# A change to a kernel

A Trainium2 kernel in Tile. Each change is traced through the code before it is run; then its result is given, and at the end why.

## The inputs

From the reference program:

~~~python
kernel_name = 'mk_conv_preact_d2_conv_nchw512_2547f3'
~~~

The reference program's inputs, by name, type and shape:

~~~text
x: float32 [4, 512, 64, 64]
L0_conv_norm_g: float32 [512]
L0_conv_norm_b: float32 [512]
L0_conv_in_proj_w: float32 [512, 128]
L0_conv_conv_w: float32 [256, 4]
L0_conv_conv_b: float32 [256]
L0_conv_x_proj_w: float32 [40, 256]
L0_conv_dt_proj_w: float32 [256, 8]
L0_conv_dt_proj_b: float32 [256]
L0_conv_A_log: float32 [256, 16]
L0_conv_D_param: float32 [256]
L0_conv_out_proj_w: float32 [128, 256]
L0_conv_proj_w: float32 [512, 512]
L0_conv_proj_b: float32 [512]
L0_conv_skip_scale: float32 [1]
L1_conv_w_qkv: float32 [1536, 512]
L1_conv_b_qkv: float32 [1536]
L1_conv_w_out: float32 [512, 512]
L1_conv_b_out: float32 [512]
~~~

## The kernel

This version passes the check below.

~~~python
from contextlib import ExitStack
import concourse.bass as bass
import concourse.tile as tile
from concourse import mybir
from concourse.masks import make_identity
from concourse._compat import with_exitstack
F32 = mybir.dt.float32
BF16 = mybir.dt.bfloat16
AF = mybir.ActivationFunctionType
ALU = mybir.AluOpType
AX = mybir.AxisListType
P = 128
T = 512
NST = 16
NTAP = 4
RANK = 8
GROUP = 16
HEAD = 64
@with_exitstack
def kernel_body(
    ctx: ExitStack,
    tc: tile.TileContext,
    x: bass.AP,
    norm_g: bass.AP,
    norm_b: bass.AP,
    in_w: bass.AP,
    conv_w: bass.AP,
    conv_b: bass.AP,
    xp_w: bass.AP,
    dt_w: bass.AP,
    dt_b: bass.AP,
    a_log: bass.AP,
    d_par: bass.AP,
    op_w: bass.AP,
    proj_w: bass.AP,
    proj_b: bass.AP,
    skip: bass.AP,
    wqk: bass.AP,
    wv: bass.AP,
    b_qkv: bass.AP,
    w_out: bass.AP,
    b_out: bass.AP,
    out: bass.AP,
):
    nc = tc.nc
    B, C, L = x.shape
    NC = C // P
    NT = L // T
    DI = conv_b.shape[0]
    NH = DI // P
    SUB = T // P
    LANE = 32
    CUT = T - T // 4
    BLK = 32
    KS = P // BLK
    NQ = NST // KS
    NJ = P // BLK
    const = ctx.enter_context(tc.tile_pool(name="const", bufs=1))
    small = ctx.enter_context(tc.tile_pool(name="small", bufs=2))
    wk = ctx.enter_context(tc.tile_pool(name="wk", bufs=2))
    LEAD = 2
    dram = ctx.enter_context(tc.tile_pool(name="dram", bufs=2, space=bass.MemoryType.DRAM))
    ps_y = ctx.enter_context(tc.tile_pool(name="ps_y", bufs=1, space=bass.MemoryType.PSUM))
    ps_c = ctx.enter_context(tc.tile_pool(name="ps_c", bufs=1, space=bass.MemoryType.PSUM))
    ps_d = ctx.enter_context(tc.tile_pool(name="ps_d", bufs=LEAD, space=bass.MemoryType.PSUM))
    ps_w = ctx.enter_context(tc.tile_pool(name="ps_w", bufs=4, space=bass.MemoryType.PSUM))
    held, now, due = [0], [None], []
    def work_bank(name, behind=1):
        held[0] += behind
        return ps_w.tile([P, T], F32, tag="w", name=name)
    def free(n=1):
        held[0] -= n
    def later(n, what):
        done = []
        def both():
            what()
            done.append(True)
        if now[0] is None:
            both()
        else:
            due.append((now[0] + n, both))
        return done
    def until(*done):
        while not all(done):
            yield "wait"
    def pause(n):
        return until(later(n, lambda: None))
    def room(when="wait"):
        while now[0] is not None and held[0] >= limit[0]:
            yield when
    limit, norming = [0], []
    def cols(v, b):
        return v[b].rearrange("(c p) l -> p c l", p=P)
    def mm(out_, lhsT, rhs, abreast=1, **how):
        work["mm"] += (0.25 if rhs.dtype == BF16 else 1.0) * rhs.shape[-1] / T / abreast
        nc.tensor.matmul(out_, lhsT, rhs, **how)
    work = {"mm": 0.0}
    def no_tile(spare=0):
        return now[0] is not None and held_x[0] + spare >= TILES
    def new_tile(name):
        held_x[0] += 1
        return wk.tile([P, NC, T], F32, tag="x", name=name, bufs=TILES)
    def load_now(src, name):
        xt = new_tile(name)
        nc.sync.dma_start(xt, src)
        return xt
    def load(src, name):
        while no_tile():
            yield "wait"
        return load_now(src, name)
    TILES = 3
    held_x = [0]
    def free_x():
        held_x[0] -= 1
    def load_x(b, t, why):
        return load(cols(x, b)[:, :, t * T : (t + 1) * T], f"x{why}_{b}_{t}")
    ident = const.tile([P, P], F32, tag="ident", name="ident")
    make_identity(nc, ident)
    ones = const.tile([P, LANE], F32, tag="ones", name="ones")
    nc.vector.memset(ones, 1.0)
    mean = const.tile([P, 1], F32, tag="mean", name="mean")
    nc.vector.memset(mean, 0.0)
    for i in range(NC):
        nc.vector.memset(mean[i * LANE : i * LANE + 1, :], 1.0 / C)
    grp = const.tile([P, P // GROUP, GROUP], F32, tag="grp", name="grp")
    nc.gpsimd.memset(grp, 1.0 / GROUP)
    nc.gpsimd.affine_select(
        out=grp, in_=grp, compare_op=ALU.is_ge, fill=0.0, base=0,
        pattern=[[-GROUP, P // GROUP], [0, GROUP]], channel_multiplier=1,
    )
    nc.gpsimd.affine_select(
        out=grp, in_=grp, compare_op=ALU.is_ge, fill=0.0, base=GROUP - 1,
        pattern=[[GROUP, P // GROUP], [0, GROUP]], channel_multiplier=-1,
    )
    grp = grp.rearrange("p g i -> p (g i)")
    sel = const.tile([P, NQ, KS, BLK], BF16, tag="sel", name="sel")
    nc.vector.memset(sel, 0.0)
    for i in range(1, 4):
        r = slice(i * LANE, (i + 1) * LANE)
        nc.vector.tensor_copy(
            sel[r].rearrange("p q k i -> p (q k) i"),
            ident[r, i * LANE : i * LANE + NST].unsqueeze(2).to_broadcast([LANE, NST, BLK]),
        )
    sel = sel.rearrange("p q k i -> p q (k i)")
    minus = const.tile([P, P], BF16, tag="minus", name="minus")
    nc.vector.memset(minus, 0.0)
    nc.vector.tensor_scalar(minus[2 * LANE :, :], ident[2 * LANE :, :], -1.0, None, ALU.mult)
    fold = const.tile([P, BLK], F32, tag="fold", name="fold")
    for k in range(KS):
        r = slice(k * BLK, (k + 1) * BLK)
        nc.vector.tensor_copy(fold[r, :], ident[r, r])
    eps = const.tile([P, 1], F32, tag="eps", name="eps")
    nc.vector.memset(eps, 1e-5)
    mhalf = const.tile([P, NC], F32, tag="mhalf", name="mhalf")
    nc.vector.memset(mhalf, -0.5)
    def column(v, n, name):
        t = const.tile([P, n], F32, tag=name, name=name)
        nc.scalar.dma_start(t, v.rearrange("(c p) -> p c", p=P))
        return t
    def rows(v, t, queue=nc.scalar):
        queue.dma_start(t, v.rearrange("(c p) f -> p c f", p=P))
        return t
    def const_rows(v, name):
        return rows(v, const.tile([P, v.shape[0] // P, v.shape[1]], F32, tag=name, name=name))
    w_cv = const.tile([P, NTAP, DI], F32, tag="w_cv", name="w_cv")
    w_x = wk.tile([P, DI], F32, tag="bx", name="w_x", bufs=3)
    nc.scalar.dma_start(w_x, in_w[:, 0:DI])
    conv_bc = wk.tile([P, NTAP, DI], F32, tag="h", name="conv_bc", bufs=2)
    nc.scalar.dma_start(conv_bc, conv_w.partition_broadcast(P))
    nc.vector.tensor_tensor(w_cv, conv_bc, w_x.unsqueeze(1).to_broadcast([P, NTAP, DI]), ALU.mult)
    w_z = const.tile([P, DI], F32, tag="w_z", name="w_z")
    nc.scalar.dma_start(w_z, in_w[:, DI : 2 * DI])
    cb = column(conv_b, NH, "cb")
    w_xp = const.tile([P, NH, P], F32, tag="w_xp", name="w_xp")
    nc.vector.memset(w_xp, 0.0)
    for i in range(1, 4):
        nc.scalar.dma_start(
            w_xp[:, :, i * LANE : i * LANE + NST],
            xp_w[:, RANK + NST : RANK + 2 * NST].rearrange("(c p) f -> p c f", p=P),
        )
    nc.scalar.dma_start(
        w_xp[:, :, 0 : RANK + NST],
        xp_w[:, 0 : RANK + NST].rearrange("(c p) f -> p c f", p=P),
    )
    nc.scalar.dma_start(
        w_xp[:, :, LANE + NST : LANE + NST + RANK], xp_w[:, 0:RANK].rearrange("(c p) f -> p c f", p=P)
    )
    w_dt = const.tile([NH * LANE, P], F32, tag="w_dt", name="w_dt")
    nc.vector.memset(w_dt, 0.0)
    for e in range(NH):
        r = e * (LANE + NST)
        nc.scalar.dma_start(w_dt[r : r + RANK, :], dt_w[:, e * P : (e + 1) * P])
    dtb = column(dt_b, NH, "dtb")
    dpar = column(d_par, NH, "dpar")
    dg = const.tile([P, NH, P], F32, tag="dg", name="dg")
    for e in range(NH):
        nc.vector.tensor_scalar(dg[:, e, :], ident, dpar[:, e : e + 1], None, ALU.mult)
    g_sb = column(norm_g, NC, "g_sb")
    b_sb = column(norm_b, NC, "b_sb")
    skd = ident
    a_sb = rows(a_log, wk.tile([P, NH, NST], F32, tag="sq", name="a_sb", bufs=4))
    w_op = const_rows(op_w, "w_op")
    sk = const.tile([P, 1], F32, tag="sk", name="sk")
    nc.scalar.dma_start(sk, skip.partition_broadcast(P))
    w_pr = const_rows(proj_w, "w_pr")
    pb = column(proj_b, NC, "pb")
    w_qk = const_rows(wqk, "w_qk")
    bqk = const.tile([P, 2 * C], BF16, tag="bqk", name="bqk")
    b_all = wk.tile([P, 2 * C], F32, tag="bx", name="b_all", bufs=3)
    nc.scalar.dma_start(b_all, b_qkv[0 : 2 * C].partition_broadcast(P))
    bv = column(b_qkv[2 * C : 3 * C], NC, "bv")
    bo = column(b_out, NC, "bo")
    nc.vector.tensor_copy(bqk, b_all)
    for i in (2, 3):
        r = slice(i * LANE, P)
        nc.vector.tensor_tensor(b_all[r, :], b_all[r, :], bqk[r, :], ALU.subtract)
        nc.vector.tensor_copy(bqk[r, :], b_all[r, :])
    a_k = wk.tile([P, NH, KS, NQ], F32, tag="sq", name="a_k", bufs=4)
    nc.scalar.activation(a_k, a_sb.rearrange("p e (q k) -> p e k q", k=KS), AF.Exp)
    nc.vector.tensor_scalar(a_k, a_k, -1.0, None, ALU.mult)
    a_t = const.tile([P, NH, NJ, NQ], F32, tag="a_t", name="a_t")
    for k in range(KS):
        for j in range(NJ):
            nc.sync.dma_start(
                a_t[k * BLK : (k + 1) * BLK, :, j, :], a_k[j * BLK : (j + 1) * BLK, :, k, :]
            )
    nc.vector.tensor_scalar(skd, ident, sk, None, ALU.mult)
    for o in range(NC):
        pw = work_bank(f"pw_{o}")
        for c in range(NC):
            mm(
                pw[:, 0:1], w_pr[:, c, o * P : (o + 1) * P], b_sb[:, c : c + 1],
                start=(c == 0), stop=(c == NC - 1),
            )
        nc.vector.tensor_tensor(pb[:, o : o + 1], pb[:, o : o + 1], pw[:, 0:1], ALU.add)
    for c in range(NC):
        nc.vector.tensor_scalar(w_pr[:, c, :], w_pr[:, c, :], g_sb[:, c : c + 1], None, ALU.mult)
    def stats_tile(name):
        return small.tile([P, NC, NT, 6], F32, tag="stats", name=name)
    def stats_end(stats, name):
        mv = small.tile([P, NC, 2], F32, tag="mv", name=f"mv_{name}")
        for c in range(NC):
            nc.vector.bn_aggr(mv[:, c, :], stats[:, c, :, :].rearrange("p t s -> p (t s)"))
        cm = small.tile([P, NC], F32, tag="cm", name=f"cm_{name}")
        nc.vector.tensor_copy(cm, mv[:, :, 0])
        pm = work_bank(f"pm_{name}")
        mm(pm[:, 0:NC], grp, cm, start=True, stop=True)
        gm = small.tile([P, NC], F32, tag="gm", name=f"gm_{name}")
        nc.vector.tensor_copy(gm, pm[:, 0:NC])
        dev = small.tile([P, NC], F32, tag="dev", name=f"dev_{name}")
        nc.vector.tensor_tensor(dev, cm, gm, ALU.subtract)
        nc.vector.tensor_tensor(dev, dev, dev, ALU.mult)
        nc.vector.tensor_tensor(dev, dev, mv[:, :, 1], ALU.add)
        pv = work_bank(f"pv_{name}")
        mm(pv[:, 0:NC], grp, dev, start=True, stop=True)
        gr = small.tile([P, NC], F32, tag="gr", name=f"gr_{name}", bufs=4)
        nc.vector.tensor_scalar(gr, pv[:, 0:NC], 1e-5, None, ALU.add)
        free(2)
        nc.gpsimd.tensor_tensor(gr, gr, mhalf, ALU.pow)
        off = small.tile([P, NC], F32, tag="off", name=f"off_{name}", bufs=4)
        ngm = small.tile([P, NC], F32, tag="ngm", name=f"ngm_{name}", bufs=4)
        nc.vector.tensor_scalar(ngm, gm, -1.0, None, ALU.mult)
        nc.vector.tensor_tensor(off, ngm, gr, ALU.mult)
        return gr, off, ngm
    def group_norm(dst, xt, norm):
        gr, off, _ = norm
        for c in range(NC):
            nc.scalar.activation(
                dst[:, c, :], xt[:, c, :], AF.Identity,
                bias=off[:, c : c + 1], scale=gr[:, c : c + 1],
            )
            if c == 1:
                yield "free"
        yield
    def bc(v, n):
        return v.unsqueeze(1).to_broadcast([P, n, v.shape[-1]])
    def layer_norm(v, name, gained):
        def means(parts, what, when):
            yield from room()
            sums = work_bank(f"{what}_sums_{name}")
            for c in range(NC):
                mm(
                    sums[c * LANE : (c + 1) * LANE, :], ones, parts[c],
                    start=True, stop=True, abreast=NC,
                )
            got = wk.tile([P, T], F32, tag="sq", name=f"{what}_got_{name}", bufs=4)
            def take():
                nc.scalar.copy(got, sums)
                free()
            copied = later(2, take)
            yield
            yield from until(copied)
            yield when
            yield from room(when)
            bank = work_bank(f"{what}_{name}")
            mm(bank, mean.to_broadcast([P, P]), got, start=True, stop=True)
            return bank
        while norming:
            yield "wait"
        norming.append(name)
        mu = yield from means([v[:, c, :] for c in range(NC)], "mu", "one ahead")
        yield "wide"
        nc.vector.tensor_tensor(v, v, bc(mu, NC), ALU.subtract)
        free()
        yield "free"
        sqs = []
        for c in range(NC):
            sqs.append(wk.tile([P, T], F32, tag="sq", name=f"sq_{name}_{c}", bufs=4))
            nc.scalar.activation(sqs[c], v[:, c, :], AF.Square)
            if c == 1:
                yield "free"
        var = yield from means(sqs, "var", "two ahead")
        rs = wk.tile([P, T], F32, tag="sq", name=f"rs_{name}", bufs=4)
        def root():
            nc.scalar.activation(rs, var, AF.Ln, bias=eps)
            nc.scalar.activation(var, rs, AF.Exp, scale=-0.5)
        rooted = later(2, root)
        yield
        yield from until(rooted)
        yield "wide"
        nc.vector.tensor_tensor(v, v, bc(var, NC), ALU.mult)
        free()
        norming.clear()
        yield
        if gained:
            for c in range(NC):
                nc.scalar.activation(
                    v[:, c, :], v[:, c, :], AF.Identity,
                    bias=b_sb[:, c : c + 1], scale=g_sb[:, c : c + 1],
                )
                if c % 2:
                    yield "free"
    def normed(xn, pad, prev_pad, b, t, norm):
        body = xn[:, :, NTAP - 1 : NTAP - 1 + T]
        nc.sync.dma_start(body, cols(x, b)[:, :, t * T : (t + 1) * T])
        yield "free"
        if prev_pad is None:
            nc.gpsimd.memset(xn[:, :, 0 : NTAP - 1], 0.0)
        else:
            nc.gpsimd.tensor_copy(xn[:, :, 0 : NTAP - 1], prev_pad)
        yield from group_norm(body, body, norm)
        yield from layer_norm(body, f"a_{b}_{t}", True)
        nc.gpsimd.tensor_copy(pad, xn[:, :, T : T + NTAP - 1])
    def projected(ym, stats, x1, b, t):
        nm = f"{b}_{t}"
        yield from layer_norm(ym, f"b_{nm}", False)
        while no_tile():
            yield "wait"
        xt = new_tile(f"xr_{nm}")
        taken = []
        def take(o, pp):
            nc.scalar.activation(xt[:, o, :], pp, AF.Identity, bias=pb[:, o : o + 1])
            free()
        for o in range(NC):
            yield from room()
            pp = work_bank(f"pp_{nm}_{o}")
            for c in range(NC):
                mm(
                    pp, w_pr[:, c, o * P : (o + 1) * P], ym[:, c, :],
                    start=(c == 0), stop=(c == NC - 1),
                )
                if c == 1:
                    yield "more"
            taken.append(later(2, lambda o=o, pp=pp: take(o, pp)))
            yield
        yield from until(*taken)
        nc.gpsimd.dma_start(xt, cols(x, b)[:, :, t * T : (t + 1) * T], accum_op=ALU.add)
        yield from pause(4)
        for o in range(NC):
            nc.vector.bn_stats(stats[:, o, t, :], xt[:, o, :])
            if o % 2:
                yield
        nc.sync.dma_start(x1, xt)
        later(2, free_x)
    def inputs(f, xn, c, nm):
        xz = f["xz"] = wk.tile([P, 2, NH, T], F32, tag="xz", name=f"xz_{nm}", bufs=3)
        pc = [None] * NH
        def taps(e, ks):
            for k in ks:
                mm(
                    pc[e], w_cv[:, k, e * P : (e + 1) * P], xn[:, c, k : k + T],
                    start=(k == 0), stop=(k == NTAP - 1),
                )
        def take(e):
            nc.scalar.activation(xz[:, 0, e, :], pc[e], AF.Identity, bias=cb[:, e : e + 1])
        for e in range(NH):
            pc[e] = work_bank(f"pc_{nm}_{e}", 0)
            taps(e, range(NTAP // 2))
            yield
            taps(e, range(NTAP // 2, NTAP))
            later(2, lambda e=e: take(e))
            yield
        for e in range(NH):
            pz = work_bank(f"pz_{nm}_{e}", 0)
            mm(
                pz, w_z[:, e * P : (e + 1) * P], xn[:, c, NTAP - 1 : NTAP - 1 + T],
                start=True, stop=True,
            )
            later(2, lambda e=e, pz=pz: nc.scalar.copy(xz[:, 1, e, :], pz))
            yield
    def time_banks(f, nm):
        f["pt"] = [work_bank(f"pt_{nm}_{e}", 0) for e in range(NH)]
        for e in range(NH):
            r = slice(e * LANE, (e + 1) * LANE)
            mm(f["pt"][e], w_dt[r, :], f["dtr"][r, :], start=True, stop=True, abreast=NH)
    def time_steps(f, nm):
        for e in range(NH):
            nc.scalar.activation(
                f["both"][:, 0, e, :], f["pt"][e], AF.Softplus, bias=dtb[:, e : e + 1]
            )
    def to_rows(f, v, nm):
        if v:
            nc.gpsimd.tensor_tensor(f["both"][:, 1], f["both"][:, 0], f["xz"][:, 0], ALU.mult)
        d_rows = dram.tile([P, NH, T], F32, tag=f"d_rows{v}", name=f"d_rows{v}_{nm}")
        nc.sync.dma_start(d_rows, f["both"][:, v])
        f["d_rows", v] = d_rows
    def spread(f, e, nm):
        d = wk.tile([P, 2, NJ, T], F32, tag="d_all", name=f"d_all_{nm}_{e}")
        for v in range(2):
            src = f["d_rows", v].rearrange("(j i) e t -> i e j t", i=BLK)[:, e]
            for k in range(KS):
                nc.sync.dma_start(d[k * BLK : (k + 1) * BLK, v], src)
        f["d_all", e] = d
    def mixers(f, nm):
        pd = work_bank(f"pd_{nm}", 0)
        for e in range(NH):
            mm(pd, w_xp[:, e, :], f["xz"][:, 0, e, :], start=(e == 0), stop=(e == NH - 1))
        yield
        f["both"] = wk.tile([P, 2, NH, T], F32, tag="dt", name=f"dt_{nm}", bufs=1)
        dtr = f["dtr"] = f["both"][0 : 2 * LANE, 1, NH - 1, :]
        nc.scalar.copy(dtr, pd[0 : 2 * LANE, :])
        b_rows = f["b_rows"] = dram.tile([NST, T], F32, tag="b_rows", name=f"b_rows_{nm}", bufs=3)
        nc.sync.dma_start(b_rows, dtr[RANK : RANK + NST, :])
        c_rows = f["c_rows"] = dram.tile(
            [NST, T - CUT], F32, tag="c_rows", name=f"c_rows_{nm}", bufs=3
        )
        nc.sync.dma_start(c_rows, dtr[LANE : LANE + NST, CUT:])
        parts = f["parts"] = wk.tile([P, CUT], BF16, tag="parts", name=f"parts_{nm}", bufs=3)
        nc.scalar.copy(parts, pd[:, :CUT])
        for i in (2, 3):
            yield
            mm(pd[:, :CUT], minus, parts, start=False, stop=True, skip_group_check=True)
            yield
            nc.scalar.copy(parts[i * LANE :, :], pd[i * LANE :, :CUT])
    JJ = NJ // 2
    SLOTS = NH * NQ * JJ
    AWAY = (2, 10)
    BEHIND = [s + 1 for s in AWAY]
    def place(g):
        n, r = divmod(g, SLOTS)
        e, r = divmod(r, NQ * JJ)
        return n, e, *divmod(r, JJ)
    b_all, c_all, c_sb, dAs, bxs, hs, ys = {}, {}, {}, {}, {}, {}, {}
    def for_states(dst, rows_, q):
        for k in range(KS):
            nc.sync.dma_start(
                dst[k * BLK : (k + 1) * BLK, :], rows_[q * KS + k, :].partition_broadcast(BLK)
            )
    def b_row(g):
        n, e, q, _ = place(g)
        b_all[g // JJ] = wk.tile([P, T], F32, tag="b_all", name=f"b_all_{g}", bufs=3)
        for_states(b_all[g // JJ], fs[n]["b_rows"], q)
    def c_tail(g):
        n, e, q, _ = place(g)
        c_sb[g // JJ] = wk.tile([P, T - CUT], F32, tag="c_sb", name=f"c_sb_{g}", bufs=2)
        for_states(c_sb[g // JJ], fs[n]["c_rows"], q)
    def c_row(g):
        n, e, q, _ = place(g)
        got = ps_c.tile([P, CUT], F32, tag="c", name=f"c_all_{g}")
        mm(got, sel[:, q, :], fs[n]["parts"], start=True, stop=True)
        c_all[g // JJ] = got
    def decay(k):
        n, e, q, jj = place(k // 2)
        j = jj * 2 + k % 2
        dAs[k] = ps_d.tile([P, T], F32, tag="dA", name=f"dA_{k}")
        nc.scalar.activation(
            dAs[k], fs[n]["d_all", e][:, 0, j, :], AF.Exp, scale=a_t[:, e, j, q : q + 1]
        )
    def drive(g):
        n, e, q, jj = place(g)
        bxs[g] = wk.tile([P, 2, T], F32, tag="bx", name=f"bx_{g}", bufs=3)
        nc.gpsimd.tensor_tensor(
            bxs[g], fs[n]["d_all", e][:, 1, jj * 2 : jj * 2 + 2, :], bc(b_all[g // JJ], 2), ALU.mult
        )
    def slot(g, last, after):
        n, e, q, jj = place(g)
        b, t, c = steps[n]
        if g + 2 < last:
            drive(g + 2)
        if jj == 0:
            if g + 3 * JJ < last:
                b_row(g + 3 * JJ)
            hs[g // JJ] = wk.tile([P, NJ, T], F32, tag="h", name=f"h_{g}", bufs=2)
        elif g + 1 < last:
            c_tail(g + 1)
        h = hs[g // JJ]
        for i in range(2):
            j = jj * 2 + i
            nc.vector.tensor_tensor_scan(
                h[:, j, :], dAs.pop(2 * g + i), bxs[g][:, i, :],
                0.0 if t == 0 else st[:, c, e, q, j : j + 1], ALU.mult, ALU.add,
            )
            if 2 * g + i + LEAD < 2 * last:
                decay(2 * g + i + LEAD)
            if i == 0 and g and (g - 1) % SLOTS not in BEHIND:
                product(g - 1, last)
        del bxs[g]
        if jj == JJ - 1:
            nc.gpsimd.tensor_copy(st[:, c, e, q, :], h[:, :, T - 1])
            nc.gpsimd.tensor_tensor(
                h[:, :, CUT:], h[:, :, CUT:], bc(c_sb.pop(g // JJ), NJ), ALU.mult
            )
        if g % SLOTS in BEHIND:
            product(g, last)
        after()
    def product(g, last):
        _, _, _, jj = place(g)
        own = hs[g // JJ][:, jj * 2 : jj * 2 + 2, :CUT]
        nc.vector.tensor_tensor(own, own, bc(c_all[g // JJ], 2), ALU.mult)
        if jj == JJ - 1:
            if g + 1 < last:
                c_row(g + 1)
            fold_states(g)
    def fold_states(g):
        n, e, q, _ = place(g)
        if q == 0:
            ys[n, e] = ps_y.tile([P, T], F32, tag="y", name=f"y_{n}_{e}")
            mm(ys[n, e], dg[:, e, :], fs[n]["xz"][:, 0, e, :], start=True, stop=False)
        h = hs.pop(g // JJ)
        for j in range(NJ):
            mm(
                ys[n, e][j * BLK : (j + 1) * BLK, :], fold, h[:, j, :],
                start=False, stop=(q == NQ - 1), abreast=NJ,
            )
    def take_y(f, n, e):
        nc.scalar.copy(f["xz"][:, 0, e, :], ys.pop((n, e)))
    def gate(f, e):
        nc.gpsimd.tensor_tensor(
            f["xz"][:, 1, e, :], f["xz"][:, 1, e, :], f["xz"][:, 0, e, :], ALU.mult
        )
    def out_proj(f, xn, c, nm):
        po = f["po"] = work_bank(f"po_{nm}", 0)
        mm(po, skd, xn[:, c, NTAP - 1 : NTAP - 1 + T], start=True, stop=False)
        for e in range(NH):
            mm(po, w_op[:, e, :], f["xz"][:, 1, e, :], start=False, stop=(e == NH - 1))
    def with_skip(f, xn, c):
        nc.scalar.copy(xn[:, c, NTAP - 1 : NTAP - 1 + T], f["po"])
    def stats0(stats, b):
        for t in range(NT):
            xt = yield from load_x(b, t, "s")
            yield
            for c in range(NC):
                nc.vector.bn_stats(stats[:, c, t, :], xt[:, c, :])
                if c == NC - 1:
                    later(1, free_x)
                if c % 2:
                    yield "wait" if c == NC - 1 else None
    def attention(b, x1s, stats):
        both = wk.tile([P, NC, C], F32, tag="m3", name=f"kq_{b}", bufs=1)
        kq = both[:, 0, 0 : C // 2].rearrange("p (c d) -> p c d", c=NC)
        tiles = {}
        def fetch(t, why, spare=1):
            if t < NT and t not in tiles and not no_tile(spare):
                x1 = load_now(x1s[t], f"x{why}_{b}_{t}")
                tiles[t] = x1, pause(2)
        def fetched(t, why):
            fetch(t, why)
            while t not in tiles:
                yield "wait"
                fetch(t, why, 0)
            x1, landing = tiles.pop(t)
            yield from landing
            return x1
        qk, ready = {}, {}
        def relu(i, pq):
            nc.scalar.activation(qk[i], pq, AF.Relu)
            free()
        def add(pk, first):
            if first:
                nc.vector.tensor_copy(kq, pk)
            else:
                nc.vector.tensor_tensor(kq, pk, kq, ALU.add)
            free()
        def sums(v):
            yield from until(ready.pop(2 * v), ready.pop(2 * v + 1))
            yield from room()
            q, k = qk.pop(2 * v), qk.pop(2 * v + 1)
            pk = work_bank(f"pk_{b}_{v}")[:, 0 : C // 2].rearrange("p (c d) -> p c d", c=NC)
            for p in range(NC):
                for i in range(P // HEAD):
                    r = slice(p * P + i * HEAD, p * P + (i + 1) * HEAD)
                    mm(
                        pk[i * HEAD : (i + 1) * HEAD, p, :], q[:, r], k[:, r],
                        start=(p == 0), stop=(p == NC - 1), skip_group_check=True,
                    )
            return later(2, lambda: add(pk, v == 0))
        fetch(0, "a")
        yield
        norm = stats_end(stats, f"b{b}")
        yield
        for v in range(NT * SUB):
            t, u = divmod(v, SUB)
            if u == 0:
                gn = yield from fetched(t, "a")
                yield "free"
                yield from group_norm(gn, gn, norm)
            for j in range(2):
                yield from room()
                i = 2 * v + j
                pq = work_bank(f"pq_{b}_{i}")
                mm(
                    pq, sel[:, 0, 0:1].to_broadcast([P, P]), bqk[:, j * C : (j + 1) * C],
                    start=True, stop=False,
                )
                for c in range(NC):
                    mm(
                        pq, gn[:, c, u * P : (u + 1) * P], w_qk[:, c, j * C : (j + 1) * C],
                        start=False, stop=(c == NC - 1),
                    )
                    if c == 1:
                        yield "more"
                qk[i] = both[:, 1 + i % 3, :]
                ready[i] = later(2, lambda i=i, pq=pq: relu(i, pq))
                if u:
                    fetch(t + 1, "a")
                if (u, j) == (SUB - 1, 1):
                    later(1, free_x)
                yield
                if v and j == 0:
                    yield from sums(v - 1)
                    yield
        added = yield from sums(NT * SUB - 1)
        yield
        yield from until(added)
        m2 = yield from load(w_out.rearrange("(c p) f -> p c f", p=P), f"w_o_{b}")
        w_v = yield from load(wv.rearrange("(c p) f -> p c f", p=P), f"w_v_{b}")
        kqn = wk.tile([P, NC, P], F32, tag="res", name=f"kqn_{b}", bufs=1)
        nc.gpsimd.memset(kqn, 0.0)
        nrm = small.tile([P, NC], F32, tag="nrm", name=f"nrm_{b}")
        nc.vector.tensor_reduce(nrm, kq, AX.X, ALU.add)
        nc.vector.tensor_scalar(nrm, nrm, 1e-6, None, ALU.add)
        nc.vector.reciprocal(nrm, nrm)
        for i in range(P // HEAD):
            r = slice(i * HEAD, (i + 1) * HEAD)
            nc.vector.tensor_tensor(
                kqn[r, :, r], kq[r, :, :],
                nrm[r, :].unsqueeze(2).to_broadcast([HEAD, NC, HEAD]), ALU.mult,
            )
        yield
        taken = []
        def take2(p, pm):
            nc.scalar.copy(m2[:, p, :], pm)
            free()
        for p in range(NC):
            yield from room()
            pm = work_bank(f"pm2_{b}_{p}")
            mm(pm, kqn[:, p, :], m2[:, p, :], start=True, stop=True)
            taken.append(later(2, lambda p=p, pm=pm: take2(p, pm)))
            yield
        yield from until(*taken)
        gr, _, ngm = norm
        m3 = wk.tile([P, NC, C], F32, tag="m3", name=f"m3_{b}", bufs=1)
        taken = []
        def take3(m, pm):
            nc.scalar.activation(m3[:, m, :], pm, AF.Copy, scale=gr[:, m : m + 1])
            free()
        for m in range(NC):
            yield from room()
            pm = work_bank(f"pm3_{b}_{m}")
            for p in range(NC):
                mm(
                    pm, w_v[:, p, m * P : (m + 1) * P], m2[:, p, :],
                    start=(p == 0), stop=(p == NC - 1),
                )
                if p == 1:
                    yield "more"
            taken.append(later(2, lambda m=m, pm=pm: take3(m, pm)))
            yield
        yield from until(*taken)
        fetch(0, "b")
        ob = small.tile([P, NC], F32, tag="ob", name=f"ob_{b}")
        taken = []
        def offset(o, pm):
            nc.vector.tensor_tensor(ob[:, o : o + 1], pm[:, 0:1], bo[:, o : o + 1], ALU.add)
            free()
        for o in range(NC):
            yield from room()
            pm = work_bank(f"pob_{b}_{o}")
            for p in range(NC):
                mm(
                    pm[:, 0:1], m2[:, p, o * P : (o + 1) * P], bv[:, p : p + 1],
                    start=(p == 0), stop=False,
                )
            for m in range(NC):
                mm(
                    pm[:, 0:1], m3[:, m, o * P : (o + 1) * P], ngm[:, m : m + 1],
                    start=False, stop=(m == NC - 1),
                )
            taken.append(later(2, lambda o=o, pm=pm: offset(o, pm)))
            yield
        yield from until(*taken)
        free_x()
        free_x()
        for o in range(NC):
            for k in range(P // BLK):
                r = slice(k * BLK, (k + 1) * BLK)
                v = m3[r, o, o * P + k * BLK : o * P + (k + 1) * BLK]
                nc.vector.tensor_tensor(v, v, fold[r, :], ALU.add)
        def store(t, o, pp):
            res = wk.tile([P, T], F32, tag="res", name=f"res_{b}_{t}_{o}", bufs=1)
            nc.scalar.activation(res, pp, AF.Identity, bias=ob[:, o : o + 1])
            nc.sync.dma_start(cols(out, b)[:, o, t * T : (t + 1) * T], res)
            free()
        for t in range(NT):
            x1 = yield from fetched(t, "b")
            for o in range(NC):
                yield from room()
                pp = work_bank(f"pr_{b}_{t}_{o}")
                for m in range(NC):
                    mm(
                        pp, m3[:, m, o * P : (o + 1) * P], x1[:, m, :],
                        start=(m == 0), stop=(m == NC - 1),
                    )
                    if m == 1:
                        yield "more"
                later(2, lambda t=t, o=o, pp=pp: store(t, o, pp))
                fetch(t + 1, "b")
                if o == NC - 1:
                    later(1, free_x)
                yield
    steps = [(b, t, c) for b in range(B) for t in range(NT) for c in range(NC)]
    N = len(steps)
    names = [f"{b}_{t}_{c}" for b, t, c in steps]
    fs = [{} for _ in steps]
    xn, pads = {}, {}
    norms, stats1, x1s = {}, {}, {}
    st = const.tile([P, NC, NH, NQ, NJ], F32, tag="st", name="st")
    def run(pieces):
        for _ in pieces:
            pass
    def input_norm(b):
        stats = stats_tile(f"st0_{b}")
        yield from stats0(stats, b)
        norms[b] = stats_end(stats, f"a{b}")
        yield
    def tile_norm(b, t):
        xn[b, t] = wk.tile([P, NC, NTAP - 1 + T], F32, tag="xn", name=f"xn_{b}_{t}", bufs=3)
        pads[b, t] = small.tile([P, NC, NTAP - 1], F32, tag="pad", name=f"pad_{b}_{t}")
        yield from normed(
            xn[b, t], pads[b, t], pads[b, t - 1] if t else None, b, t, norms[b]
        )
    def leave(b, t):
        if t == 0:
            stats1[b] = stats_tile(f"st1_{b}")
            x1s[b] = [
                dram.tile([P, NC, T], F32, tag="x1", name=f"x1_{b}_{i}", bufs=3 * NT)
                for i in range(NT)
            ]
        ym = xn[b, t][:, :, NTAP - 1 : NTAP - 1 + T]
        yield from projected(ym, stats1[b], x1s[b][t], b, t)
        if t == NT - 1:
            add_to(rest, attention(b, x1s[b], stats1[b]))
    def step_inputs(n):
        b, t, c = steps[n]
        return inputs(fs[n], xn[b, t], c, names[n])
    def silu(n):
        nc.scalar.activation(fs[n]["xz"], fs[n]["xz"], AF.Silu)
    ahead, late, rest, light = [], [], [], []
    def add_to(queue, pieces):
        queue.append([pieces, None])
    ANYWHERE = ("wide", "one ahead", "two ahead")
    def one(queue, may=ANYWHERE):
        while queue:
            if queue[0][1] not in (None, "wait", "more", "free") and queue[0][1] not in may:
                return False
            queue[0][1] = next(queue[0][0], queue)
            if queue[0][1] is not queue:
                return queue[0][1] != "wait"
            queue.pop(0)
        return False
    run(input_norm(0))
    run(tile_norm(0, 0))
    run(step_inputs(0))
    silu(0)
    run(mixers(fs[0], names[0]))
    b_row(0)
    c_tail(0)
    time_banks(fs[0], names[0])
    time_steps(fs[0], names[0])
    for v in range(2):
        to_rows(fs[0], v, names[0])
    spread(fs[0], 0, names[0])
    for g in range(JJ, 3 * JJ, JJ):
        b_row(g)
    c_row(0)
    for g in range(2):
        drive(g)
    run(step_inputs(1))
    silu(1)
    run(mixers(fs[1], names[1]))
    nc.scalar.preload_act_table_set("natural_log_exp_and_others")
    for k in range(LEAD):
        decay(k)
    with tc.manual_schedule():
        credit, seen, mix, held[0], held_x[0] = 0.0, work["mm"], iter(()), 0, 0
        for n, (b, t, c) in enumerate(steps):
            f, nm = fs[n], names[n]
            before = fs[n - 1] if n else None
            nxt = fs[n + 1] if n + 1 < N else None
            front = step_inputs(n + 2) if n + 2 < N else iter(())
            last_mix, mix = mix, mixers(fs[n + 2], names[n + 2]) if n + 2 < N else iter(())
            if c == 0 and (t + 1 < NT or b + 1 < B):
                add_to(ahead, tile_norm(b, t + 1) if t + 1 < NT else tile_norm(b + 1, 0))
            if c == 0 and t == 0 and b + 1 < B:
                add_to(light, input_norm(b + 1))
            assert c != 2 or not ahead
            for s in range(SLOTS):
                def after():
                    nonlocal credit, seen
                    now[0] = n * SLOTS + s
                    for what in [w for at, w in due if at <= now[0]]:
                        what()
                    due[:] = [d for d in due if d[0] > now[0]]
                    if s == 0 and before is not None:
                        take_y(before, n - 1, 1)
                    if s == SLOTS // 2:
                        take_y(f, n, 0)
                    if s < 1:
                        next(last_mix, None)
                    if s == 1:
                        spread(f, 1, nm)
                        if before is not None:
                            gate(before, 1)
                        if nxt is not None:
                            time_banks(nxt, names[n + 1])
                    if s == 2 and nxt is not None:
                        nc.scalar.preload_act_table_set("softplus")
                        time_steps(nxt, names[n + 1])
                        nc.scalar.preload_act_table_set("natural_log_exp_and_others")
                    if s == 5 and before is not None:
                        pb_, pt_, pc_ = steps[n - 1]
                        with_skip(before, xn[pb_, pt_], pc_)
                        if pc_ == NC - 1:
                            add_to(late, leave(pb_, pt_))
                    if s in (2, 4, 5, 6, 7, 8):
                        next(front, None)
                    if s == 3 and nxt is not None:
                        to_rows(nxt, 0, names[n + 1])
                        to_rows(nxt, 1, names[n + 1])
                    if s == 3 and before is not None:
                        pb_, pt_, pc_ = steps[n - 1]
                        out_proj(before, xn[pb_, pt_], pc_, names[n - 1])
                    if s == 9:
                        gate(f, 0)
                        if nxt is not None:
                            spread(nxt, 0, names[n + 1])
                    if s == 10 and n + 2 < N:
                        silu(n + 2)
                        nc.scalar.preload_act_table_set("natural_log_exp_and_others")
                    if s >= 11:
                        next(mix, None)
                    may = [
                        what for k, what in ((0, "wide"), (1, "one ahead"), (2, "two ahead"))
                        if any(a - 2 * k <= s <= a - k for a in AWAY) or (k == 2 and s >= SLOTS - 2)
                    ]
                    if light and light[0][1] == "wait" or s in AWAY and not any(
                        q and q[0][1] == "wide" for q in (ahead, late)
                    ):
                        one(light)
                    limit[0] = 3 if 9 <= s < 13 else 2
                    credit = min(credit + 3.5 - (work["mm"] - seen), 2.6)
                    busy = False
                    for queue in (ahead, late, rest):
                        kind = queue[0][1] if queue else None
                        if queue is ahead or kind == "free" or credit > 0 or kind == "more" and not busy:
                            start = work["mm"]
                            one(queue, ANYWHERE if queue is ahead and (c, s) > (1, 4) else may)
                            credit -= work["mm"] - start
                            busy = busy or work["mm"] - start > 1
                    seen = work["mm"]
                slot(n * SLOTS + s, N * SLOTS, after)
            fs[n - 1].clear() if n else None
        product(N * SLOTS - 1, N * SLOTS)
        now[0] = None
        for _, what in due:
            what()
    take_y(fs[N - 1], N - 1, 1)
    gate(fs[N - 1], 1)
    out_proj(fs[N - 1], xn[B - 1, NT - 1], NC - 1, names[N - 1])
    with_skip(fs[N - 1], xn[B - 1, NT - 1], NC - 1)
    add_to(late, leave(B - 1, NT - 1))
    while late or rest:
        one(late) or one(rest)
def kernel(**inputs):
    import numpy as _np
    import concourse.bacc as _bacc
    import concourse.tile as _tile
    from concourse import mybir as _mybir
    from concourse.bass_utils import run_bass_kernel_spmd as _run
    a = {k: _np.asarray(v) for k, v in inputs.items()}
    x = a["x"]
    n_b, n_c, hh, ww = x.shape
    l0 = {k[8:]: v for k, v in a.items() if k.startswith("L0_conv_")}
    l1 = {k[8:]: v for k, v in a.items() if k.startswith("L1_conv_")}
    heads = n_c // HEAD
    laid = {
        "x": x.reshape(n_b, n_c, hh * ww),
        "norm_g": l0["norm_g"],
        "norm_b": l0["norm_b"],
        "in_w": l0["in_proj_w"].T,
        "conv_w": l0["conv_w"].T,
        "conv_b": l0["conv_b"],
        "xp_w": l0["x_proj_w"].T,
        "dt_w": l0["dt_proj_w"].T,
        "dt_b": l0["dt_proj_b"],
        "a_log": l0["A_log"],
        "d_par": l0["D_param"],
        "op_w": l0["out_proj_w"].T,
        "proj_w": l0["proj_w"].T,
        "proj_b": l0["proj_b"],
        "skip": l0["skip_scale"],
        "wqk": l1["w_qkv"][: 2 * n_c].T,
        "wv": l1["w_qkv"][2 * n_c :],
        "b_qkv": l1["b_qkv"],
        "w_out": l1["w_out"].reshape(n_c, HEAD, heads).transpose(2, 1, 0).reshape(n_c, n_c),
        "b_out": l1["b_out"],
    }
    nc = _bacc.Bacc("TRN2", target_bir_lowering=False, num_devices=1)
    arrays, args = {}, []
    for name, v in laid.items():
        v = _np.ascontiguousarray(v)
        arrays[f"in_{name}_dram"] = v
        args.append(
            nc.dram_tensor(f"in_{name}_dram", v.shape, _mybir.dt.from_np(v.dtype), kind="ExternalInput").ap()
        )
    args.append(
        nc.dram_tensor("out_0_dram", (n_b, n_c, hh * ww), _mybir.dt.from_np(_np.dtype("float32")), kind="ExternalOutput").ap()
    )
    with _tile.TileContext(nc) as tc:
        kernel_body(tc, *args)
    r = _run(nc, [arrays], core_ids=[0])
    return r.results[0]["out_0_dram"].reshape(n_b, n_c, hh, ww)
~~~

## The check

Each version is built for the chip and then run in the instruction-level simulator with its race detector on. The run must end, and the outputs must be finite and agree with the reference within bounds. A version can fail by a data race, a semaphore race, a deadlock, NaN or inf, wrong values, a read of memory that it has not written, or a refusal by the build. The simulator fills memory that was never written with NaN and refuses most reads of bytes that still belong to an earlier tile. Tile gives a tile its slot at its first write; tiles of one tag take their slots in the order in which the code first writes them, while other ready work may be reordered; a deadlock over slots is found when the kernel is built. The race detector takes semaphore waits and drains, with what follows from them, as order. Queue order serves between TensorE's matmuls and transposes, except in the row-tile case below; on another engine it does not order a compute instruction's write after an earlier compute instruction's read, whatever the distance. It also counts as data races, when nothing orders them, two engines on one PSUM bank and 32-partition quadrant, reads included; two matmuls from different row tiles of one tiling mode into one bank and quadrant; and two Pool instructions in which different Q7 cores both read or both write the same 16 partitions, the cores being counted from each operand's start partition. A wait on an engine's compute instruction covers its earlier compute instructions. Most reads of SBUF or PSUM bytes last written under another tensor's name are refused, padding included.

## Change 1, to the kernel above

~~~diff
--- before.py
+++ after.py
@@ -58,12 +58,12 @@
     const = ctx.enter_context(tc.tile_pool(name="const", bufs=1))
     small = ctx.enter_context(tc.tile_pool(name="small", bufs=2))
     wk = ctx.enter_context(tc.tile_pool(name="wk", bufs=2))
-    LEAD = 2
+    LEAD = 3
     dram = ctx.enter_context(tc.tile_pool(name="dram", bufs=2, space=bass.MemoryType.DRAM))
     ps_y = ctx.enter_context(tc.tile_pool(name="ps_y", bufs=1, space=bass.MemoryType.PSUM))
     ps_c = ctx.enter_context(tc.tile_pool(name="ps_c", bufs=1, space=bass.MemoryType.PSUM))
     ps_d = ctx.enter_context(tc.tile_pool(name="ps_d", bufs=LEAD, space=bass.MemoryType.PSUM))
-    ps_w = ctx.enter_context(tc.tile_pool(name="ps_w", bufs=4, space=bass.MemoryType.PSUM))
+    ps_w = ctx.enter_context(tc.tile_pool(name="ps_w", bufs=3, space=bass.MemoryType.PSUM))
     held, now, due = [0], [None], []
     def work_bank(name, behind=1):
         held[0] += behind
@@ -287,7 +287,7 @@
             def take():
                 nc.scalar.copy(got, sums)
                 free()
-            copied = later(2, take)
+            copied = later(1, take)
             yield
             yield from until(copied)
             yield when
@@ -314,7 +314,7 @@
         def root():
             nc.scalar.activation(rs, var, AF.Ln, bias=eps)
             nc.scalar.activation(var, rs, AF.Exp, scale=-0.5)
-        rooted = later(2, root)
+        rooted = later(1, root)
         yield
         yield from until(rooted)
         yield "wide"
@@ -361,7 +361,7 @@
                 )
                 if c == 1:
                     yield "more"
-            taken.append(later(2, lambda o=o, pp=pp: take(o, pp)))
+            taken.append(later(1, lambda o=o, pp=pp: take(o, pp)))
             yield
         yield from until(*taken)
         nc.gpsimd.dma_start(xt, cols(x, b)[:, :, t * T : (t + 1) * T], accum_op=ALU.add)
@@ -388,7 +388,7 @@
             taps(e, range(NTAP // 2))
             yield
             taps(e, range(NTAP // 2, NTAP))
-            later(2, lambda e=e: take(e))
+            later(1, lambda e=e: take(e))
             yield
         for e in range(NH):
             pz = work_bank(f"pz_{nm}_{e}", 0)
@@ -396,7 +396,7 @@
                 pz, w_z[:, e * P : (e + 1) * P], xn[:, c, NTAP - 1 : NTAP - 1 + T],
                 start=True, stop=True,
             )
-            later(2, lambda e=e, pz=pz: nc.scalar.copy(xz[:, 1, e, :], pz))
+            later(1, lambda e=e, pz=pz: nc.scalar.copy(xz[:, 1, e, :], pz))
             yield
     def time_banks(f, nm):
         f["pt"] = [work_bank(f"pt_{nm}_{e}", 0) for e in range(NH)]
@@ -593,7 +593,7 @@
                         pk[i * HEAD : (i + 1) * HEAD, p, :], q[:, r], k[:, r],
                         start=(p == 0), stop=(p == NC - 1), skip_group_check=True,
                     )
-            return later(2, lambda: add(pk, v == 0))
+            return later(1, lambda: add(pk, v == 0))
         fetch(0, "a")
         yield
         norm = stats_end(stats, f"b{b}")
@@ -620,7 +620,7 @@
                     if c == 1:
                         yield "more"
                 qk[i] = both[:, 1 + i % 3, :]
-                ready[i] = later(2, lambda i=i, pq=pq: relu(i, pq))
+                ready[i] = later(1, lambda i=i, pq=pq: relu(i, pq))
                 if u:
                     fetch(t + 1, "a")
                 if (u, j) == (SUB - 1, 1):
@@ -655,7 +655,7 @@
             yield from room()
             pm = work_bank(f"pm2_{b}_{p}")
             mm(pm, kqn[:, p, :], m2[:, p, :], start=True, stop=True)
-            taken.append(later(2, lambda p=p, pm=pm: take2(p, pm)))
+            taken.append(later(1, lambda p=p, pm=pm: take2(p, pm)))
             yield
         yield from until(*taken)
         gr, _, ngm = norm
@@ -674,7 +674,7 @@
                 )
                 if p == 1:
                     yield "more"
-            taken.append(later(2, lambda m=m, pm=pm: take3(m, pm)))
+            taken.append(later(1, lambda m=m, pm=pm: take3(m, pm)))
             yield
         yield from until(*taken)
         fetch(0, "b")
@@ -696,7 +696,7 @@
                     pm[:, 0:1], m3[:, m, o * P : (o + 1) * P], ngm[:, m : m + 1],
                     start=False, stop=(m == NC - 1),
                 )
-            taken.append(later(2, lambda o=o, pm=pm: offset(o, pm)))
+            taken.append(later(1, lambda o=o, pm=pm: offset(o, pm)))
             yield
         yield from until(*taken)
         free_x()
@@ -723,7 +723,7 @@
                     )
                     if m == 1:
                         yield "more"
-                later(2, lambda t=t, o=o, pp=pp: store(t, o, pp))
+                later(1, lambda t=t, o=o, pp=pp: store(t, o, pp))
                 fetch(t + 1, "b")
                 if o == NC - 1:
                     later(1, free_x)
@@ -825,7 +825,7 @@
                         take_y(before, n - 1, 1)
                     if s == SLOTS // 2:
                         take_y(f, n, 0)
-                    if s < 1:
+                    if s < 2:
                         next(last_mix, None)
                     if s == 1:
                         spread(f, 1, nm)
@@ -837,7 +837,7 @@
                         nc.scalar.preload_act_table_set("softplus")
                         time_steps(nxt, names[n + 1])
                         nc.scalar.preload_act_table_set("natural_log_exp_and_others")
-                    if s == 5 and before is not None:
+                    if s == 4 and before is not None:
                         pb_, pt_, pc_ = steps[n - 1]
                         with_skip(before, xn[pb_, pt_], pc_)
                         if pc_ == NC - 1:
@@ -857,7 +857,7 @@
                     if s == 10 and n + 2 < N:
                         silu(n + 2)
                         nc.scalar.preload_act_table_set("natural_log_exp_and_others")
-                    if s >= 11:
+                    if s >= 12:
                         next(mix, None)
                     may = [
                         what for k, what in ((0, "wide"), (1, "one ahead"), (2, "two ahead"))
@@ -867,8 +867,8 @@
                         q and q[0][1] == "wide" for q in (ahead, late)
                     ):
                         one(light)
-                    limit[0] = 3 if 9 <= s < 13 else 2
-                    credit = min(credit + 3.5 - (work["mm"] - seen), 2.6)
+                    limit[0] = 1 if s in (SLOTS - 1, 0, 1, 2) else 2
+                    credit = min(credit + 3.7 - (work["mm"] - seen), 2.6)
                     busy = False
                     for queue in (ahead, late, rest):
                         kind = queue[0][1] if queue else None
~~~

### Trace

1. Diff in order.
- `LEAD` 2→3: `ps_d` has 3 banks, `decay` runs one tile further ahead.
- `ps_w` bufs 4→3, tag "w".
- `later(2, …)`→`later(1, …)` for `take`, `root`, the `pp` take, the `pc` take, the `pz` copy, `add`, `relu`, `take2`, `take3`, `offset`, `store`: ScalarE or VectorE reads of "w" banks come a slot sooner.
- `s < 1`→`s < 2` and `s >= 11`→`s >= 12`: the `mixers` calls move by one slot.
- `with_skip`/`leave` go from s==5 to s==4.
- `limit[0]`: was 3 for 9..12, else 2; now 1 for s in (15, 0, 1, 2), else 2.
- `credit` grows by 3.7 instead of 3.5.

2. PSUM size. 1 (`ps_y`) + 1 (`ps_c`, 384 fp32 padded to a bank) + 3 + 3 = 8 banks. The Trainium skill's PSUM page gives 8 banks of 2 KiB per partition, so the build has space.

3. Is `LEAD` 3 consistent? Start: `decay(0..2)` fill three banks. Slot 0, i=0: the scan pops `dAs[0]`, then `decay(3)` takes that bank. Middle, g=6, i=1: `decay(16)` is `place(8)`, e=1, whose `d_all` came from `spread(f, 1, nm)` at s==1. g=14, i=1: `decay(32)` is step n+1, e=0, spread at s==9. End: `2 * g + i + LEAD < 2 * last` stops it. Each write follows the scan that frees its bank; this closes.

4. Are the `mixers` calls still complete? NH=2, NQ=4, JJ=2 give SLOTS=16. The generator needs six `next` calls: mm; copies; mm; copy; mm; copy. Slots 12..15 give four, s=0 and s=1 give two. At s==1 `next(last_mix, None)` stands before `time_banks`, so `pd` is read out before the `pt` banks. `both` (bufs=1) is rewritten at s=13, after `to_rows` at s==3. Parts of step n+1 are complete at s=1 of step n, long before `c_row` uses them. Closed.

5. Is `silu` at s=10 still after its inputs? `front` is called at s = 2, 4, 5, 6, 7, 8. `pz_1` is written at s=8 and copied by the due list at s=9. Closed by `if at <= now[0]`, run first in `after`.

6. `with_skip` at s==4: `out_proj` is written at s==3, so `po` exists. `leave` starts afterwards and reads `xn` only after that write. Closed.

7. Foreground "w" banks, counted at the end of each slot's foreground part:
- s=12..15 and 0: `pd`, 1.
- s=1: `pd` gone, `pt` two, 2.
- s=2: `pt` read by `time_steps`, then `pc_0`, 1.
- s=3: `pc_0` (only half its taps done) and `po`, 2.
- s=4: `po` read first, 1. s=5..8: 1. s=9..11: 0.

The old code had foreground plus limit at most 4: for example s=3 gave 2+2, s=11 gave 1+3. With 3 banks, s=1 gives 2+1=3 and s=12 gives 1+2=3. But s=3 gives 2+2=4, because 3 is not in `(SLOTS - 1, 0, 1, 2)`.

8. Does a carry hurt s=1? A layer-norm bank plus one attention bank may be held at s=14. The attention bank finishes through `kind == "more" and not busy` at s=15 and is freed at s=0, as the norm work is at most 1.0 per slot and does not set `busy`. New allocation at 15, 0 needs `held[0] < 1`. So 2+1 at s=1 holds.

9. Can background banks actually reach two at s=3? Take a step with c==0 in a later batch, with `attention` in `rest`. `ahead` receives `tile_norm` before s=0. It is called every slot regardless of credit:
- s=0: DMA into `body`, yields "free".
- s=1: pad, `group_norm` c=0, 1, yields "free".
- s=2: c=2, 3, yields.
- s=3: `layer_norm`; with `norming` empty, `yield from room()` passes while held is below 2, and `sums` is allocated and written.

At s=2, `rest` may enter `room()` with held 0 < 1, allocate `pq`, write the bias and two matmuls, and stop at `yield "more"`. Credit is capped at 2.6 and this part costs about 2.25, so it is affordable. The `pq` cadence under limit 1 (allocate, finish, free two slots later) permits s=2 as an allocation slot.

10. Follow that order at s=3. "w" banks live: `pc_0`, `po`, `pq`; then `sums`, the fourth tile for three slots. TensorE order: `po` matmuls, `sums` (needs a slot), later the rest of `pq`, and at s=4 the rest of `pc_0`.
- `pq` is released by `relu`, which needs its last matmuls, queued on TensorE behind `sums`.
- `pc_0` is released by `take` at s=5, which needs taps queued behind `sums`.
- `po` is released by `with_skip`, a ScalarE copy at s==4. The due list runs first in that `after`, so ScalarE has `nc.scalar.copy(got, sums)` ahead of it, and that waits on `sums`.

Inside `tc.manual_schedule()` the written order is taken as each engine's order. The skill's PSUM page calls the ScalarE queue strict FIFO and has matmuls start and complete in program order, so no queue steps around. This is a cycle over the slots of tag "w".

11. Is every four-bank case a cycle? If `sums` is written first and `pq` is the fourth, `got` is copied at s=4 before any blocked work, and TensorE only stalls. So the failure depends on which piece holds a bank entering s=3. Over many steps with `attention` beside `tile_norm`, the bad order is likely but depends on B and on the credit. `light` adds another route: `stats_end` calls `work_bank` without `room()` and can resume from "wait" at s=3.

12. Forecast. Data ordering stays with Tile and the earlier reads still follow their matmuls, so races and wrong values are unlikely. The weak place is the slot budget of `ps_w` at s=3, 2+2 banks against 3, with `with_skip` queued behind a read of the blocked bank. A slot deadlock found at the build is expected, the remaining doubt being whether the bad interleaving occurs.

Verdict before the run: it deadlocks (chance of passing: 32 in 100).

### Result

The version deadlocked.

~~~text
DeadlockException: Deadlock detected!
Tile mu_sums_a_3_2_43533 (needed by I-43534, InstMatmult from kernel.py::96) is waiting for a slot of tag 'w' of pool 'ps_w' (bufs=3); all of that tag's slots are held by pc_3_1_2_0_43492, po_3_0_3_43529, pq_2_5_43497.
Tile bx_1609_43603 (needed by I-43604, InstTensorTensor from kernel.py::482) is waiting for a slot of tag 'bx' of pool 'wk' (bufs=3); all of that tag's slots are held by bx_1606_43541, bx_1607_43560, bx_1608_43580.
Tile b_all_1614_43637 (needed by I-43638, InstDMACopy from kernel.py::456) is waiting for a slot of tag 'b_all' of pool 'wk' (bufs=3); all of that tag's slots are held by b_all_1608_43465, b_all_1610_43543, b_all_1612_43582.
If the tiles on a line above must be live at the same time, raise bufs= for their tag or give some of them another tag.
  line 939, in kernel: with _tile.TileContext(nc) as tc:
~~~

## Trying a fix

Steps 7, 9 and 10 found this: `pc_3_1_2_0`, `po_3_0_3` and half-built `pq_2_5` fill the three slots when `mu_sums_a_3_2` arrives at s=3. The new `limit[0]` must also be 1 there. Step 11's `stats_end` bypasses that limit, so both scheduled callers need `room()`.

~~~diff
--- before.py
+++ after.py
@@ -597,4 +597,5 @@
         fetch(0, "a")
         yield
+        yield from room()
         norm = stats_end(stats, f"b{b}")
         yield
@@ -742,4 +743,5 @@
         stats = stats_tile(f"st0_{b}")
         yield from stats0(stats, b)
+        yield from room()
         norms[b] = stats_end(stats, f"a{b}")
         yield
@@ -868,5 +870,5 @@
                     ):
                         one(light)
-                    limit[0] = 1 if s in (SLOTS - 1, 0, 1, 2) else 2
+                    limit[0] = 1 if s in (SLOTS - 1, 0, 1, 2, 3) else 2
                     credit = min(credit + 3.7 - (work["mm"] - seen), 2.6)
                     busy = False
~~~

At s=3 the two foreground banks now meet at most one background bank, and `stats_end` also waits for room; its `pv` can reuse the bank that `gm` has released. Waiting moves `mu_sums` to s=4, still before its s=8 continuation, so `assert c != 2 or not ahead` should hold. The remaining risk is that the changed cadence delays other pieces and exposes a slot cycle over `xn`, `x` or another tag. The bank count itself closes at three. Chance of passing: 80 in 100.

The patched version passed the check.

The run confirms that the three edits together build and pass; the patched version was not run on a chip. No run tested the two `room()` lines alone, so the need for them is not proven. The patch cures the fault: at s=3 a piece that asks `room()` no longer starts while another background bank is held. It gives up that overlap and keeps `LEAD` 3, the three `ps_w` banks and the earlier reads.

## Why change 1 failed

A tile that waits for a slot needs at least one holder whose release does not stand behind it, either in its engine's written order or through another engine that waits for it; `tc.manual_schedule()` keeps that order. Here the rest of `pq_2_5` and of `pc_3_1_2_0` stood behind `mu_sums` on TensorE, and the copy that frees `po_3_0_3` stood on ScalarE behind the copy that reads `mu_sums`. Before the change `ps_w` had four banks, so two foreground and two background banks fitted at s=3. The `bx` and `b_all` lines of the message likely follow from the stopped scan.

On a chip. The build stops while the instructions are being ordered, so no program exists and nothing reaches a chip.

The trace in hindsight. The forecast of a deadlock was right. Steps 7, 9 and 10 decided it. The doubt of steps 11 and 12, whether the bad order occurs, is settled: it does, in the norm of batch 3, tile 2. The second route named in step 11, `stats_end` without `room()`, is closed in the patched version, for `attention` as well as for `light`; no run showed it failing.

To carry over. When a bank is taken from a shared tag under a hand-kept limit, add foreground and background holders for every slot of the loop, and where they exceed the banks, see whether at least one holder can be freed without the tile that waits, following the order on its own engine and on the engines that read it.
